# DLRM tower: pair products written straight into a padded layer-1 operand with folded triangle rows, a two-slot gather ring, and a reordered per-group schedule

A Trainium2 kernel in raw Bass, reviewed for correctness before it was run.

## The reference

~~~python
import numpy as np
import jax
import jax.numpy as jnp
def _softmax(x, axis=-1):
    return jax.nn.softmax(x, axis=axis)
def _gelu(x):
    return jax.nn.gelu(x, approximate=True)
def _silu(x):
    return jax.nn.silu(x)
def _sigmoid(x):
    return jax.nn.sigmoid(x)
def _layernorm(x, axis=-1, eps=1e-05):
    m = jnp.mean(x, axis=axis, keepdims=True)
    v = jnp.var(x, axis=axis, keepdims=True)
    return (x - m) / jnp.sqrt(v + eps)
def _scatter_add(tgt, idx, src, axis=0):
    return tgt.at[idx].add(src)
def _segment_sum(src, seg, n):
    return jax.ops.segment_sum(src, seg, n)
kernel_name = 'mk_dlrm_tower_d1_rec_r8_b0b5d6'
def setup_inputs(seed: int=0):
    np.random.seed(seed)
    _w = jnp.asarray
    def _rec_inputs():
        import jax
        import jax.numpy as jnp
        _tk = jax.random.key(seed)
        dense_ctx = jax.random.normal(jax.random.fold_in(_tk, 190), (2048, 16), jnp.float32)
        ids = jnp.stack([jax.random.randint(jax.random.fold_in(_tk, 200 + f), (2048,), 0, v, jnp.int32) for f, v in enumerate([1250, 125000, 12500, 1000, 1250, 1000, 1250, 1250, 1250, 1250, 12500, 1250, 1250, 1250, 12500, 12500, 12500, 1000, 12500, 12500, 1250, 1000, 12500, 1250, 1000, 1250, 1250])], axis=1)
        tbl_0 = 0.05 * jax.random.normal(jax.random.fold_in(_tk, 500 + 0), (1250, 128), jnp.float32)
        tbl_1 = 0.05 * jax.random.normal(jax.random.fold_in(_tk, 500 + 1), (125000, 128), jnp.float32)
        tbl_2 = 0.05 * jax.random.normal(jax.random.fold_in(_tk, 500 + 2), (12500, 128), jnp.float32)
        tbl_3 = 0.05 * jax.random.normal(jax.random.fold_in(_tk, 500 + 3), (1000, 128), jnp.float32)
        tbl_4 = 0.05 * jax.random.normal(jax.random.fold_in(_tk, 500 + 4), (1250, 128), jnp.float32)
        tbl_5 = 0.05 * jax.random.normal(jax.random.fold_in(_tk, 500 + 5), (1000, 128), jnp.float32)
        tbl_6 = 0.05 * jax.random.normal(jax.random.fold_in(_tk, 500 + 6), (1250, 128), jnp.float32)
        tbl_7 = 0.05 * jax.random.normal(jax.random.fold_in(_tk, 500 + 7), (1250, 128), jnp.float32)
        tbl_8 = 0.05 * jax.random.normal(jax.random.fold_in(_tk, 500 + 8), (1250, 128), jnp.float32)
        tbl_9 = 0.05 * jax.random.normal(jax.random.fold_in(_tk, 500 + 9), (1250, 128), jnp.float32)
        tbl_10 = 0.05 * jax.random.normal(jax.random.fold_in(_tk, 500 + 10), (12500, 128), jnp.float32)
        tbl_11 = 0.05 * jax.random.normal(jax.random.fold_in(_tk, 500 + 11), (1250, 128), jnp.float32)
        tbl_12 = 0.05 * jax.random.normal(jax.random.fold_in(_tk, 500 + 12), (1250, 128), jnp.float32)
        tbl_13 = 0.05 * jax.random.normal(jax.random.fold_in(_tk, 500 + 13), (1250, 128), jnp.float32)
        tbl_14 = 0.05 * jax.random.normal(jax.random.fold_in(_tk, 500 + 14), (12500, 128), jnp.float32)
        tbl_15 = 0.05 * jax.random.normal(jax.random.fold_in(_tk, 500 + 15), (12500, 128), jnp.float32)
        tbl_16 = 0.05 * jax.random.normal(jax.random.fold_in(_tk, 500 + 16), (12500, 128), jnp.float32)
        tbl_17 = 0.05 * jax.random.normal(jax.random.fold_in(_tk, 500 + 17), (1000, 128), jnp.float32)
        tbl_18 = 0.05 * jax.random.normal(jax.random.fold_in(_tk, 500 + 18), (12500, 128), jnp.float32)
        tbl_19 = 0.05 * jax.random.normal(jax.random.fold_in(_tk, 500 + 19), (12500, 128), jnp.float32)
        tbl_20 = 0.05 * jax.random.normal(jax.random.fold_in(_tk, 500 + 20), (1250, 128), jnp.float32)
        tbl_21 = 0.05 * jax.random.normal(jax.random.fold_in(_tk, 500 + 21), (1000, 128), jnp.float32)
        tbl_22 = 0.05 * jax.random.normal(jax.random.fold_in(_tk, 500 + 22), (12500, 128), jnp.float32)
        tbl_23 = 0.05 * jax.random.normal(jax.random.fold_in(_tk, 500 + 23), (1250, 128), jnp.float32)
        tbl_24 = 0.05 * jax.random.normal(jax.random.fold_in(_tk, 500 + 24), (1000, 128), jnp.float32)
        tbl_25 = 0.05 * jax.random.normal(jax.random.fold_in(_tk, 500 + 25), (1250, 128), jnp.float32)
        tbl_26 = 0.05 * jax.random.normal(jax.random.fold_in(_tk, 500 + 26), (1250, 128), jnp.float32)
        _rk = jax.random.fold_in(_tk, 7)
        W_top1 = 0.0521996 * jax.random.normal(jax.random.fold_in(_tk, 801), (367, 512), jnp.float32)
        W_top2 = 0.0441942 * jax.random.normal(jax.random.fold_in(_tk, 802), (512, 256), jnp.float32)
        W_top3 = 0.0625 * jax.random.normal(jax.random.fold_in(_tk, 803), (256, 1), jnp.float32)
        b_top1 = jnp.zeros((512,), jnp.float32)
        b_top2 = jnp.zeros((256,), jnp.float32)
        return (dense_ctx, ids, tbl_0, tbl_1, tbl_2, tbl_3, tbl_4, tbl_5, tbl_6, tbl_7, tbl_8, tbl_9, tbl_10, tbl_11, tbl_12, tbl_13, tbl_14, tbl_15, tbl_16, tbl_17, tbl_18, tbl_19, tbl_20, tbl_21, tbl_22, tbl_23, tbl_24, tbl_25, tbl_26, W_top1, b_top1, W_top2, b_top2, W_top3)
    dense_ctx, ids, tbl_0, tbl_1, tbl_2, tbl_3, tbl_4, tbl_5, tbl_6, tbl_7, tbl_8, tbl_9, tbl_10, tbl_11, tbl_12, tbl_13, tbl_14, tbl_15, tbl_16, tbl_17, tbl_18, tbl_19, tbl_20, tbl_21, tbl_22, tbl_23, tbl_24, tbl_25, tbl_26, W_top1, b_top1, W_top2, b_top2, W_top3 = _rec_inputs()
    def _L0_rec_setup():
        import jax, jax.numpy as jnp
        import numpy as np
        B, F, D = (2048, 27, 128)
        _TRIL_I, _TRIL_J = np.tril_indices(F, k=-1)
        key = jax.random.key(seed)
        features = jax.random.normal(key, (B, F, D), dtype=jnp.float32)
        return {'features': features}
    _L0_rec_all = _L0_rec_setup()
    _L0_rec_in = {k: v for k, v in _L0_rec_all.items() if k in ()}
    del _L0_rec_all
    return {'dense_ctx': dense_ctx, 'ids': ids, 'tbl_0': tbl_0, 'tbl_1': tbl_1, 'tbl_2': tbl_2, 'tbl_3': tbl_3, 'tbl_4': tbl_4, 'tbl_5': tbl_5, 'tbl_6': tbl_6, 'tbl_7': tbl_7, 'tbl_8': tbl_8, 'tbl_9': tbl_9, 'tbl_10': tbl_10, 'tbl_11': tbl_11, 'tbl_12': tbl_12, 'tbl_13': tbl_13, 'tbl_14': tbl_14, 'tbl_15': tbl_15, 'tbl_16': tbl_16, 'tbl_17': tbl_17, 'tbl_18': tbl_18, 'tbl_19': tbl_19, 'tbl_20': tbl_20, 'tbl_21': tbl_21, 'tbl_22': tbl_22, 'tbl_23': tbl_23, 'tbl_24': tbl_24, 'tbl_25': tbl_25, 'tbl_26': tbl_26, 'W_top1': W_top1, 'b_top1': b_top1, 'W_top2': W_top2, 'b_top2': b_top2, 'W_top3': W_top3}
def reference(dense_ctx, ids, tbl_0, tbl_1, tbl_2, tbl_3, tbl_4, tbl_5, tbl_6, tbl_7, tbl_8, tbl_9, tbl_10, tbl_11, tbl_12, tbl_13, tbl_14, tbl_15, tbl_16, tbl_17, tbl_18, tbl_19, tbl_20, tbl_21, tbl_22, tbl_23, tbl_24, tbl_25, tbl_26, W_top1, b_top1, W_top2, b_top2, W_top3):
    import jax
    import jax.numpy as jnp
    def _L0_rec_ref(features):
        import jax, jax.numpy as jnp
        import numpy as np
        B, F, D = (2048, 27, 128)
        _TRIL_I, _TRIL_J = np.tril_indices(F, k=-1)
        xactions = jnp.einsum('bfd,bgd->bfg', features, features)
        activations = xactions[:, _TRIL_I, _TRIL_J]
        return activations
    e = jnp.stack([tbl_0[ids[:, 0]], tbl_1[ids[:, 1]], tbl_2[ids[:, 2]], tbl_3[ids[:, 3]], tbl_4[ids[:, 4]], tbl_5[ids[:, 5]], tbl_6[ids[:, 6]], tbl_7[ids[:, 7]], tbl_8[ids[:, 8]], tbl_9[ids[:, 9]], tbl_10[ids[:, 10]], tbl_11[ids[:, 11]], tbl_12[ids[:, 12]], tbl_13[ids[:, 13]], tbl_14[ids[:, 14]], tbl_15[ids[:, 15]], tbl_16[ids[:, 16]], tbl_17[ids[:, 17]], tbl_18[ids[:, 18]], tbl_19[ids[:, 19]], tbl_20[ids[:, 20]], tbl_21[ids[:, 21]], tbl_22[ids[:, 22]], tbl_23[ids[:, 23]], tbl_24[ids[:, 24]], tbl_25[ids[:, 25]], tbl_26[ids[:, 26]]], axis=1)
    z = _L0_rec_ref(e)
    z = z.reshape(z.shape[0], -1)
    h = jnp.concatenate([z, dense_ctx], axis=1)
    h = jnp.maximum(h @ W_top1 + b_top1, 0.0)
    h = jnp.maximum(h @ W_top2 + b_top2, 0.0)
    y = h @ W_top3
    return y
_drawn_inputs = setup_inputs
def setup_inputs(seed=0):
    import zlib
    import numpy as np
    out = dict(_drawn_inputs(seed))
    spreads = {'b_top1': (0.0, 0.1), 'b_top2': (0.0, 0.1)}
    factors = {}
    for name, (base, spread) in spreads.items():
        noise = np.random.default_rng([zlib.crc32(name.encode()), seed]).standard_normal(out[name].shape)
        drawn = base * np.exp(spread * noise) if base else spread * noise
        out[name] = jnp.asarray(drawn.astype(out[name].dtype))
    for name, factor in factors.items():
        out[name] = (out[name] * factor).astype(out[name].dtype)
    return out
~~~

## The kernel before

This version passed the check below.

~~~python
from contextlib import ExitStack
import numpy as np
import concourse.bass as bass
from concourse import mybir
F32 = mybir.dt.float32
F32R = mybir.dt.float32r
I32 = mybir.dt.int32
U32 = mybir.dt.uint32
ALU = mybir.AluOpType
ACT = mybir.ActivationFunctionType
P = 128
BATCH = 2048
FEATURES = 27
DIM = 128
DENSE = 16
VOCAB = [1250, 125000, 12500, 1000, 1250, 1000, 1250, 1250, 1250, 1250, 12500, 1250, 1250, 1250,
         12500, 12500, 12500, 1000, 12500, 12500, 1250, 1000, 12500, 1250, 1000, 1250, 1250]
HIDDEN1, HIDDEN2 = 512, 256
N_HOT = 8
HOT = sorted(range(FEATURES), key=lambda f: (VOCAB[f], f))[:N_HOT]
COLD = [f for f in range(FEATURES) if f not in HOT]
N_COLD = len(COLD)
ORDER = COLD + HOT
HOT_ROWS = 125
HOT_CHUNKS = [VOCAB[f] // HOT_ROWS for f in HOT]
MAX_CHUNKS = max(HOT_CHUNKS)
CHUNK_AT = [sum(HOT_CHUNKS[:k]) for k in range(N_HOT)]
ALL_CHUNKS = sum(HOT_CHUNKS)
TILES = BATCH // P
GROUP_TILES = 2
COLS = GROUP_TILES * P
GROUPS = TILES // GROUP_TILES
ROW_RING = 4
HOT_RING = 2
STRIPS = 4
STRIP = COLS // STRIPS
PAIR_COLS = FEATURES - 1
BANK_ROWS = 16
PAIR_BANKS = STRIP // BANK_ROWS
PAIRS = FEATURES * (FEATURES - 1) // 2
IN1 = PAIRS + DENSE
K1 = [P, P, IN1 - 2 * P]
K2 = HIDDEN1 // P
M2 = HIDDEN2 // P
COLD_FILLS = [(t, c, min(4, N_COLD - c)) for t in range(GROUP_TILES) for c in range(0, N_COLD, 4)]
HOT_FILLS = [(k, min(2, N_HOT - k)) for k in range(0, N_HOT, 2)]
N_CF, N_HF = len(COLD_FILLS), len(HOT_FILLS)
TILE_CF = N_CF // GROUP_TILES
FILLS = N_CF + N_HF
FILL_RING = 4 if (2 * FILLS) % 4 == 0 else 3 if (2 * FILLS) % 3 == 0 else 2
LAYER1_AFTER, LAYER2_AFTER = N_HF - 2, N_HF - 1
def pair_pieces():
    for i in range(1, FEATURES):
        at, j = i * (i - 1) // 2, 0
        while j < i:
            n = min(i - j, P - (at + j) % P)
            yield i, j, n, (at + j) // P, (at + j) % P
            j += n
PIECES = list(pair_pieces())
MOVES = 2 * len(PIECES) + 1
def row_order():
    rows = []
    for i in range(1, FEATURES):
        for j in range(i):
            hi, lo = max(ORDER[i], ORDER[j]), min(ORDER[i], ORDER[j])
            rows.append(hi * (hi - 1) // 2 + lo)
    return rows + list(range(PAIRS, IN1))
def wait_count(engine, semaphore, count):
    if not isinstance(count, int) or count > 0:
        engine.wait_ge(semaphore, count)
def build(nc, ids, ids_hot, tables, dense, w1, w2, vectors_dram, out):
    with ExitStack() as ctx:
        def sb(name, shape, dtype=F32):
            return ctx.enter_context(nc.sbuf_tensor(name, shape, dtype))
        def sem(name):
            return ctx.enter_context(nc.semaphore(name))
        ids_sb = sb("ids_sb", [P, TILES * FEATURES], I32)
        index = sb("index", [P, ROW_RING, FEATURES], I32)
        rows = sb("rows", [P, ROW_RING, N_COLD, DIM])
        hot_ids = sb("hot_ids", [P, N_HOT, COLS], I32)
        table_hi = sb("table_hi", [P, ALL_CHUNKS, DIM], F32R)
        table_lo = sb("table_lo", [P, ALL_CHUNKS, DIM], F32R)
        one_hot = sb("one_hot", [P, HOT_RING, MAX_CHUNKS, COLS], F32R)
        row_id_int = sb("row_id_int", [P, 2, MAX_CHUNKS], I32)
        row_id = sb("row_id", [P, 2, MAX_CHUNKS])
        ident = sb("ident", [P, P])
        et = sb("et", [P, COLS, FEATURES])
        pairs = sb("pairs", [P, PAIR_COLS, P])
        zt = sb("zt", [P, len(K1), COLS])
        w1_sb = sb("w1_sb", [P, len(K1), HIDDEN1])
        w2_sb = sb("w2_sb", [P, K2, HIDDEN2])
        vectors = sb("vectors", [P, K2 + 2 * M2])
        b1_sb, b2_sb, w3_sb = vectors[:, 0:K2], vectors[:, K2:K2 + M2], vectors[:, K2 + M2:K2 + 2 * M2]
        h1 = sb("h1", [P, K2, COLS])
        h2 = sb("h2", [P, M2, COLS])
        y_sb = sb("y_sb", [P, TILES])
        raw_all = pairs[:, :, :].rearrange("p a b -> p (a b)")
        raw = [raw_all[:, s * MAX_CHUNKS * DIM:(s + 1) * MAX_CHUNKS * DIM] for s in range(2)]
        fill_ps = [ctx.enter_context(nc.psum_tensor(f"fill_ps{i}", [P, 512], F32)) for i in range(FILL_RING)]
        pair_ps = [ctx.enter_context(nc.psum_tensor(f"pair_ps{i}", [P, 512], F32)) for i in range(2)]
        mlp_ps = [ctx.enter_context(nc.psum_tensor(f"mlp_ps{i}", [P, 512], F32)) for i in range(2)]
        ids_in = sem("ids_in")
        index_ok = sem("index_ok")
        rows_in = [sem(f"rows_in{s}") for s in range(ROW_RING)]
        gather_tick = sem("gather_tick")
        hot_ids_in = [sem(f"hot_ids_in{k}") for k in range(N_HOT)]
        raw_in = [sem(f"raw_in{s}") for s in range(2)]
        hi_made = sem("hi_made")
        lo_made = sem("lo_made")
        hot_made = sem("hot_made")
        hot_used = sem("hot_used")
        consts = sem("consts")
        row_id_ok = sem("row_id_ok")
        cold_full = sem("cold_full")
        fill_moved = sem("fill_moved")
        pair_full = sem("pair_full")
        pair_moved_v = sem("pair_moved_v")
        pair_moved_a = sem("pair_moved_a")
        z_in = sem("z_in")
        w_in = sem("w_in")
        h1_full = sem("h1_full")
        h1_done = sem("h1_done")
        h2_full = sem("h2_full")
        h2_done = sem("h2_done")
        y_full = sem("y_full")
        y_done = sem("y_done")
        stored = sem("stored")
        N_W = len(K1) + 2
        block = ctx.enter_context(nc.Block())
        def periods(engine, period):
            period(0, 0)
            period(0, 1)
            with engine.Fori(1, GROUPS // 2) as turn:
                period(turn, 0)
                period(turn, 1)
        def is_first(turn, h):
            return isinstance(turn, int) and turn == 0 and h == 0
        def mlp_psum(m):
            return mlp_ps[m // 2][:, (m % 2) * COLS:(m % 2 + 1) * COLS]
        def load_hot_ids(engine, i):
            for k in range(N_HOT):
                engine.dma_start(hot_ids[0:HOT_ROWS, k, :],
                                 ids_hot[k:k + 1, bass.ds(i * COLS, COLS)].to_broadcast([HOT_ROWS, COLS])
                                 ).then_inc(hot_ids_in[k], 16)
        def move_pairs(engine, i, half, moved, copy):
            for bank in range(PAIR_BANKS):
                engine.wait_ge(pair_full, i * PAIR_BANKS + bank + 1)
                for b in range(2):
                    s = 2 * half + b
                    frm = pair_ps[bank % 2][32 * s:32 * s + PAIR_COLS, 0:BANK_ROWS * PAIR_COLS].rearrange(
                        "p (r g) -> p g r", r=BANK_ROWS)
                    at = b * STRIP + bank * BANK_ROWS
                    last = copy(pairs[32 * half:32 * half + PAIR_COLS, :, at:at + BANK_ROWS], frm)
                last.then_inc(moved, 1)
        @block.sync
        def _(sp):
            sp.dma_start(ids_sb[:, :], ids.rearrange("(p t) f -> p (t f)", t=TILES)).then_inc(ids_in, 16)
            for k, f in enumerate(HOT):
                wait_count(sp, lo_made, k - 1)
                sp.dma_start(raw[k % 2][0:HOT_ROWS, 0:HOT_CHUNKS[k] * DIM],
                             tables[f].rearrange("(p c) d -> p (c d)", p=HOT_ROWS)).then_inc(raw_in[k % 2], 16)
            def period(turn, h):
                i = 2 * turn + h
                wait_count(sp, h1_full, i)
                sp.dma_start(zt[K1[2] - DENSE:K1[2], 2, :], dense[:, bass.ds(i * COLS, COLS)]).then_inc(z_in, 16)
                sp.wait_ge(pair_moved_v, (i + 1) * PAIR_BANKS)
                sp.wait_ge(pair_moved_a, (i + 1) * PAIR_BANKS)
                for a, j, n, c, row in PIECES:
                    for half in range(2):
                        sp.dma_start(zt[row:row + n, c, half * P:(half + 1) * P],
                                     pairs[32 * half + j:32 * half + j + n, a - 1, :]).then_inc(z_in, 16)
            periods(sp, period)
            sp.wait_ge(y_done, GROUPS)
            sp.dma_start(out.rearrange("(p t) o -> p (t o)", t=TILES), y_sb[:, :]).then_inc(stored, 16)
            sp.wait_ge(stored, 16)
        @block.gpsimd
        def _(pool):
            nc.gpsimd.memset(ident[:, :], 0.0).then_inc(consts, 1)
            nc.gpsimd.iota(row_id_int[:, 0, :], pattern=[[1, MAX_CHUNKS]], base=0,
                           channel_multiplier=min(HOT_CHUNKS)).then_inc(consts, 1)
            nc.gpsimd.iota(row_id_int[:, 1, :], pattern=[[1, MAX_CHUNKS]], base=0,
                           channel_multiplier=MAX_CHUNKS).then_inc(consts, 1)
            pool.wait_ge(consts, 3)
            nc.gpsimd.affine_select(out=ident[:, :], in_=ident[:, :], compare_op=ALU.not_equal, fill=1.0, base=0,
                                    pattern=[[-1, P]], channel_multiplier=1).then_inc(consts, 1)
            pool.wait_ge(ids_in, 16)
            def period(turn, h):
                for t in range(GROUP_TILES):
                    s = h * GROUP_TILES + t
                    tile = turn * ROW_RING + s
                    if not isinstance(turn, int):
                        pool.wait_ge(cold_full, (tile - ROW_RING + 1) * TILE_CF)
                        pool.sem_inc(gather_tick, 1)
                    nc.gpsimd.tensor_copy(index[:, s, :], ids_sb[:, bass.ds(tile * FEATURES, FEATURES)]
                                          ).then_inc(index_ok, 1)
                    pool.wait_ge(index_ok, tile + 1)
                    if not isinstance(turn, int):
                        pool.sem_inc(gather_tick, 1)
                    for c, f in enumerate(COLD):
                        nc.gpsimd.indirect_dma_start(
                            out=rows[:, s, c, :], out_offset=None, in_=tables[f],
                            in_offset=bass.IndirectOffsetOnAxis(ap=index[:, s, f:f + 1].bitcast(U32), axis=0),
                        ).then_inc(rows_in[s], 16)
            periods(pool, period)
        @block.tensor
        def _(pe):
            def fill_bank(turn, h, n):
                wait_count(pe, fill_moved, (2 * turn + h) * FILLS + n + 1 - FILL_RING)
                return fill_ps[(h * FILLS + n) % FILL_RING]
            def transposes(turn, h, n0):
                for j, (t, c0, n) in enumerate(COLD_FILLS):
                    s = h * GROUP_TILES + t
                    if c0 == 0:
                        pe.wait_ge(rows_in[s], (turn + 1) * (16 * N_COLD))
                    bank = fill_bank(turn, h, n0 + j)
                    for c in range(n):
                        last = nc.tensor.transpose(bank[:, c * P:(c + 1) * P], rows[:, s, c0 + c, :], ident[:, :])
                    last.then_inc(cold_full, 1)
            def look_up(turn, h, n0, j):
                k0, n = HOT_FILLS[j]
                bank = fill_bank(turn, h, n0 + j)
                for k in range(k0, k0 + n):
                    if is_first(turn, h):
                        pe.wait_ge(hi_made, k + 1)
                        pe.wait_ge(lo_made, k + 1)
                    pe.wait_ge(hot_made, (2 * turn + h) * N_HOT + k + 1)
                    to = bank[:, (k - k0) * COLS:(k - k0 + 1) * COLS]
                    for c in range(HOT_CHUNKS[k]):
                        hot = one_hot[0:HOT_ROWS, (h * N_HOT + k) % HOT_RING, c, :]
                        nc.tensor.matmul(to, table_hi[0:HOT_ROWS, CHUNK_AT[k] + c, :], hot,
                                         start=(c == 0), stop=False)
                        last = nc.tensor.matmul(to, table_lo[0:HOT_ROWS, CHUNK_AT[k] + c, :], hot,
                                                start=False, stop=(c == HOT_CHUNKS[k] - 1))
                    last.then_inc(hot_used, 1)
            def layer1(i):
                pe.wait_ge(z_in, (i + 1) * (16 * MOVES))
                wait_count(pe, y_done, i)
                for m in range(K2):
                    for c, k in enumerate(K1):
                        last = nc.tensor.matmul(mlp_psum(m), w1_sb[0:k, c, m * P:(m + 1) * P], zt[0:k, c, :],
                                                start=(c == 0), stop=(c == len(K1) - 1))
                last.then_inc(h1_full, 1)
            def layer2(i):
                pe.wait_ge(h1_done, (i + 1) * K2)
                for m in range(M2):
                    for c in range(K2):
                        last = nc.tensor.matmul(mlp_psum(m), w2_sb[:, c, m * P:(m + 1) * P], h1[:, c, :],
                                                start=(c == 0), stop=(c == K2 - 1))
                last.then_inc(h2_full, 1)
            def layer3(i):
                pe.wait_ge(h2_done, (i + 1) * M2)
                for t in range(GROUP_TILES):
                    for c in range(M2):
                        last = nc.tensor.matmul(mlp_ps[1][:, t:t + 1], h2[:, c, t * P:(t + 1) * P],
                                                w3_sb[:, c:c + 1], start=(c == 0), stop=(c == M2 - 1))
                last.then_inc(y_full, 1)
            def all_pairs(i):
                pe.wait_ge(fill_moved, (i + 1) * FILLS)
                for bank in range(PAIR_BANKS):
                    wait_count(pe, pair_moved_v, i * PAIR_BANKS + bank - 1)
                    wait_count(pe, pair_moved_a, i * PAIR_BANKS + bank - 1)
                    for r in range(BANK_ROWS):
                        for strip in range(STRIPS):
                            row = strip * STRIP + bank * BANK_ROWS + r
                            last = nc.tensor.matmul(
                                pair_ps[bank % 2][32 * strip:32 * strip + PAIR_COLS, r * PAIR_COLS:(r + 1) * PAIR_COLS],
                                et[:, row, 0:FEATURES - 1], et[:, row, 1:FEATURES], start=True, stop=True)
                    last.then_inc(pair_full, 1)
            def period(turn, h):
                i = 2 * turn + h
                if is_first(turn, h):
                    for j in range(N_HF):
                        look_up(turn, h, 0, j)
                    transposes(turn, h, N_HF)
                else:
                    transposes(turn, h, 0)
                    for j in range(N_HF):
                        look_up(turn, h, N_CF, j)
                        if j == LAYER1_AFTER:
                            layer1(i - 1)
                        if j == LAYER2_AFTER:
                            layer2(i - 1)
                    layer3(i - 1)
                all_pairs(i)
            pe.wait_ge(consts, 4)
            pe.wait_ge(w_in, 16 * N_W)
            periods(pe, period)
            layer1(GROUPS - 1)
            layer2(GROUPS - 1)
            layer3(GROUPS - 1)
        @block.scalar
        def _(act):
            load_hot_ids(act, 0)
            for c, k in enumerate(K1):
                act.dma_start(w1_sb[0:k, c, :], w1[c * P:c * P + k, :]).then_inc(w_in, 16)
            act.dma_start(w2_sb[:, :, :], w2.rearrange("(c p) n -> p c n", p=P)).then_inc(w_in, 16)
            act.dma_start(vectors[:, :], vectors_dram).then_inc(w_in, 16)
            def bank(h, n):
                return fill_ps[(h * FILLS + n) % FILL_RING]
            def move_cold(turn, h, n0, j):
                t, c0, n = COLD_FILLS[j]
                act.wait_ge(cold_full, (2 * turn + h) * N_CF + j + 1)
                nc.scalar.copy(et[:, t * P:(t + 1) * P, c0:c0 + n].rearrange("p r f -> p f r"),
                               bank(h, n0 + j)[:, 0:n * P].rearrange("p (f r) -> p f r", f=n)).then_inc(fill_moved, 1)
            def move_hot(turn, h, n0, j):
                k0, n = HOT_FILLS[j]
                act.wait_ge(hot_used, (2 * turn + h) * N_HOT + k0 + n)
                f = N_COLD + k0
                nc.scalar.copy(et[:, :, f:f + n].rearrange("p r f -> p f r"),
                               bank(h, n0 + j)[:, 0:n * COLS].rearrange("p (f r) -> p f r", f=n)).then_inc(fill_moved, 1)
            def relu1(i):
                act.wait_ge(h1_full, i + 1)
                for m in range(K2):
                    nc.scalar.activation(h1[:, m, :], mlp_psum(m), ACT.Relu,
                                         bias=b1_sb[:, m:m + 1]).then_inc(h1_done, 1)
            def relu2(i):
                act.wait_ge(h2_full, i + 1)
                for m in range(M2):
                    nc.scalar.activation(h2[:, m, :], mlp_psum(m), ACT.Relu,
                                         bias=b2_sb[:, m:m + 1]).then_inc(h2_done, 1)
            def period(turn, h):
                i = 2 * turn + h
                if is_first(turn, h):
                    for j in range(N_HF):
                        move_hot(turn, h, 0, j)
                    for j in range(N_CF):
                        move_cold(turn, h, N_HF, j)
                else:
                    for j in range(N_CF):
                        move_cold(turn, h, 0, j)
                    for j in range(N_HF):
                        move_hot(turn, h, N_CF, j)
                        if j == LAYER1_AFTER:
                            relu1(i - 1)
                        if j == LAYER2_AFTER:
                            relu2(i - 1)
                act.wait_ge(hot_made, (i + 1) * N_HOT)
                load_hot_ids(act, i + 1)
                wait_count(act, z_in, i * (16 * MOVES))
                move_pairs(act, i, 1, pair_moved_a, nc.scalar.copy)
            act.wait_ge(w_in, 16 * N_W)
            periods(act, period)
            relu1(GROUPS - 1)
            relu2(GROUPS - 1)
        @block.vector
        def _(dve):
            dve.wait_ge(consts, 3)
            nc.vector.tensor_copy(row_id[:, :, :], row_id_int[:, :, :]).then_inc(row_id_ok, 1)
            dve.wait_ge(row_id_ok, 1)
            def cut_table(k):
                c0, c1 = CHUNK_AT[k], CHUNK_AT[k] + HOT_CHUNKS[k]
                dve.wait_ge(raw_in[k % 2], 16 * (k // 2 + 1))
                src = raw[k % 2][0:HOT_ROWS, 0:HOT_CHUNKS[k] * DIM].rearrange("p (c d) -> p c d", d=DIM)
                nc.vector.tensor_copy(table_hi[0:HOT_ROWS, c0:c1, :], src).then_inc(hi_made, 1)
                dve.wait_ge(hi_made, k + 1)
                nc.vector.tensor_tensor(table_lo[0:HOT_ROWS, c0:c1, :], src,
                                        table_hi[0:HOT_ROWS, c0:c1, :].bitcast(F32), ALU.subtract
                                        ).then_inc(lo_made, 1)
            def make_one_hot(turn, h, k):
                n = (2 * turn + h) * N_HOT + k
                dve.wait_ge(hot_ids_in[k], (2 * turn + h + 1) * 16)
                wait_count(dve, hot_used, n + 1 - HOT_RING)
                which = 0 if HOT_CHUNKS[k] == min(HOT_CHUNKS) else 1
                for c in range(HOT_CHUNKS[k]):
                    last = nc.vector.tensor_scalar(one_hot[0:HOT_ROWS, (h * N_HOT + k) % HOT_RING, c, :],
                                                   hot_ids[0:HOT_ROWS, k, :],
                                                   row_id[0:HOT_ROWS, which, c:c + 1], None, ALU.is_equal)
                last.then_inc(hot_made, 1)
            def output(i):
                dve.wait_ge(y_full, i + 1)
                nc.vector.tensor_scalar(y_sb[:, bass.ds(i * GROUP_TILES, GROUP_TILES)], mlp_ps[1][:, 0:GROUP_TILES],
                                        1.0, None, ALU.mult).then_inc(y_done, 1)
            def period(turn, h):
                i = 2 * turn + h
                for k in range(N_HOT):
                    if is_first(turn, h):
                        cut_table(k)
                    make_one_hot(turn, h, k)
                if not is_first(turn, h):
                    output(i - 1)
                wait_count(dve, z_in, i * (16 * MOVES))
                move_pairs(dve, i, 0, pair_moved_v, nc.vector.tensor_copy)
            periods(dve, period)
            output(GROUPS - 1)
            for k in range(N_HOT):
                dve.wait_ge(hot_ids_in[k], (GROUPS + 1) * 16)
def kernel(**inputs):
    import concourse.bacc as bacc
    from concourse.bass_utils import run_bass_kernel_spmd
    nc = bacc.Bacc("TRN2", target_bir_lowering=False, num_devices=1)
    arrays = {}
    def dram(name, array):
        array = np.ascontiguousarray(array)
        arrays[name] = array
        return nc.dram_tensor(name, array.shape, mybir.dt.from_np(array.dtype), kind="ExternalInput").ap()
    def by_tile(columns):
        n = columns.shape[1]
        return columns.reshape(P, TILES, n).transpose(2, 1, 0).reshape(n, BATCH)
    ids_np = np.asarray(inputs["ids"])
    hot_np = by_tile(ids_np[:, HOT])
    hot_np = np.concatenate([hot_np, hot_np[:, :COLS]], axis=1)
    ids = dram("ids_d", ids_np)
    ids_hot = dram("ids_hot_d", hot_np)
    tables = [dram(f"tbl_{f}_d", inputs[f"tbl_{f}"]) for f in range(FEATURES)]
    dense = dram("dense_d", by_tile(np.asarray(inputs["dense_ctx"])))
    w1 = dram("w1_d", np.asarray(inputs["W_top1"])[row_order()])
    w2 = dram("w2_d", inputs["W_top2"])
    vectors = dram("vectors_d", np.concatenate(
        [np.asarray(inputs[name]).reshape(-1, P).T for name in ("b_top1", "b_top2", "W_top3")], axis=1))
    out = nc.dram_tensor("out_d", (BATCH, 1), F32, kind="ExternalOutput").ap()
    build(nc, ids, ids_hot, tables, dense, w1, w2, vectors, out)
    result = run_bass_kernel_spmd(nc, [arrays], core_ids=[0])
    return result.results[0]["out_d"]
~~~

## The change

The change removes the separate `pairs` staging buffer and its more than fifty small DMAs per group. PSUM evacuation now writes pair products directly into `zt`, in 32-partition strips. Thirteen DMAs fold the short triangle rows (features 1 to 13) in behind the long ones (14 to 26), and `W_top1` is permuted and zero-padded on the host to match. The gather ring shrinks to two tiles, and one step list drives TensorE and ScalarE so that hot look-ups, transposes and the MLP layers interleave.

~~~diff
--- before.py
+++ after.py
@@ -29,43 +29,43 @@
 TILES = BATCH // P
 GROUP_TILES = 2
 COLS = GROUP_TILES * P
 GROUPS = TILES // GROUP_TILES
-ROW_RING = 4
 HOT_RING = 2
 STRIPS = 4
 STRIP = COLS // STRIPS
 PAIR_COLS = FEATURES - 1
 BANK_ROWS = 16
 PAIR_BANKS = STRIP // BANK_ROWS
+TILE_FILLS = [(c, min(4, N_COLD - c)) for c in range(0, N_COLD, 4)]
+HOT_FILLS = [(k, min(2, N_HOT - k)) for k in range(0, N_HOT, 2)]
+N_TF, N_HF = len(TILE_FILLS), len(HOT_FILLS)
+FILLS = GROUP_TILES * N_TF + N_HF
+FILL_RING = 4 if (2 * FILLS) % 4 == 0 else 3 if (2 * FILLS) % 3 == 0 else 2
+FIRST_ORDER = [("hot", j) for j in range(N_HF)] + [("tile", 0), ("tile", 1)]
+ORDER_OF_STEPS = ([("hot", 0), ("hot", 1), ("tile", 0)] + [("hot", j) for j in range(2, N_HF - 1)]
+                  + [("layer", 1), ("hot", N_HF - 1), ("layer", 2), ("tile", 1), ("layer", 3)])
 PAIRS = FEATURES * (FEATURES - 1) // 2
-IN1 = PAIRS + DENSE
-K1 = [P, P, IN1 - 2 * P]
+HALF = PAIR_COLS // 2
+SIDE = -(-(HALF + 1) // STRIPS)
+K1 = [min(P, 32 * HALF + DENSE - c * P) for c in range(SIDE)]
 K2 = HIDDEN1 // P
 M2 = HIDDEN2 // P
-COLD_FILLS = [(t, c, min(4, N_COLD - c)) for t in range(GROUP_TILES) for c in range(0, N_COLD, 4)]
-HOT_FILLS = [(k, min(2, N_HOT - k)) for k in range(0, N_HOT, 2)]
-N_CF, N_HF = len(COLD_FILLS), len(HOT_FILLS)
-TILE_CF = N_CF // GROUP_TILES
-FILLS = N_CF + N_HF
-FILL_RING = 4 if (2 * FILLS) % 4 == 0 else 3 if (2 * FILLS) % 3 == 0 else 2
-LAYER1_AFTER, LAYER2_AFTER = N_HF - 2, N_HF - 1
-def pair_pieces():
-    for i in range(1, FEATURES):
-        at, j = i * (i - 1) // 2, 0
-        while j < i:
-            n = min(i - j, P - (at + j) % P)
-            yield i, j, n, (at + j) // P, (at + j) % P
-            j += n
-PIECES = list(pair_pieces())
-MOVES = 2 * len(PIECES) + 1
-def row_order():
-    rows = []
-    for i in range(1, FEATURES):
-        for j in range(i):
-            hi, lo = max(ORDER[i], ORDER[j]), min(ORDER[i], ORDER[j])
-            rows.append(hi * (hi - 1) // 2 + lo)
-    return rows + list(range(PAIRS, IN1))
+MOVES = HALF + 1
+def place(i):
+    n = i - 1 if i <= HALF else i - 1 - HALF
+    return n % STRIPS, n // STRIPS + (SIDE if i <= HALF else 0)
+def contraction_rows():
+    def pair(i, j):
+        hi, lo = max(ORDER[i], ORDER[j]), min(ORDER[i], ORDER[j])
+        return hi * (hi - 1) // 2 + lo
+    rows = [None] * (SIDE * P)
+    for i in range(HALF + 1, FEATURES):
+        strip, chunk = place(i)
+        at, low = chunk * P + 32 * strip, FEATURES - i
+        rows[at:at + FEATURES] = [pair(i, j) for j in range(i)] + [pair(low, j) for j in range(low)]
+    rows[32 * HALF:32 * HALF + DENSE] = range(PAIRS, PAIRS + DENSE)
+    return rows
 def wait_count(engine, semaphore, count):
     if not isinstance(count, int) or count > 0:
         engine.wait_ge(semaphore, count)
 def build(nc, ids, ids_hot, tables, dense, w1, w2, vectors_dram, out):
@@ -74,35 +74,33 @@
             return ctx.enter_context(nc.sbuf_tensor(name, shape, dtype))
         def sem(name):
             return ctx.enter_context(nc.semaphore(name))
         ids_sb = sb("ids_sb", [P, TILES * FEATURES], I32)
-        index = sb("index", [P, ROW_RING, FEATURES], I32)
-        rows = sb("rows", [P, ROW_RING, N_COLD, DIM])
+        index = sb("index", [P, GROUP_TILES, FEATURES], I32)
+        rows = sb("rows", [P, GROUP_TILES, N_COLD, DIM])
         hot_ids = sb("hot_ids", [P, N_HOT, COLS], I32)
         table_hi = sb("table_hi", [P, ALL_CHUNKS, DIM], F32R)
         table_lo = sb("table_lo", [P, ALL_CHUNKS, DIM], F32R)
         one_hot = sb("one_hot", [P, HOT_RING, MAX_CHUNKS, COLS], F32R)
         row_id_int = sb("row_id_int", [P, 2, MAX_CHUNKS], I32)
         row_id = sb("row_id", [P, 2, MAX_CHUNKS])
         ident = sb("ident", [P, P])
         et = sb("et", [P, COLS, FEATURES])
-        pairs = sb("pairs", [P, PAIR_COLS, P])
-        zt = sb("zt", [P, len(K1), COLS])
         w1_sb = sb("w1_sb", [P, len(K1), HIDDEN1])
         w2_sb = sb("w2_sb", [P, K2, HIDDEN2])
         vectors = sb("vectors", [P, K2 + 2 * M2])
         b1_sb, b2_sb, w3_sb = vectors[:, 0:K2], vectors[:, K2:K2 + M2], vectors[:, K2 + M2:K2 + 2 * M2]
-        h1 = sb("h1", [P, K2, COLS])
-        h2 = sb("h2", [P, M2, COLS])
         y_sb = sb("y_sb", [P, TILES])
-        raw_all = pairs[:, :, :].rearrange("p a b -> p (a b)")
-        raw = [raw_all[:, s * MAX_CHUNKS * DIM:(s + 1) * MAX_CHUNKS * DIM] for s in range(2)]
+        work = sb("work", [P, 2 * SIDE + K2 + M2, COLS])
+        zt, h1, h2 = work[:, 0:2 * SIDE, :], work[:, 2 * SIDE:2 * SIDE + K2, :], work[:, 2 * SIDE + K2:, :]
+        work_flat = work[:, :, :].rearrange("p a b -> p (a b)")
+        raw = [work_flat[:, s * MAX_CHUNKS * DIM:(s + 1) * MAX_CHUNKS * DIM] for s in range(2)]
         fill_ps = [ctx.enter_context(nc.psum_tensor(f"fill_ps{i}", [P, 512], F32)) for i in range(FILL_RING)]
         pair_ps = [ctx.enter_context(nc.psum_tensor(f"pair_ps{i}", [P, 512], F32)) for i in range(2)]
         mlp_ps = [ctx.enter_context(nc.psum_tensor(f"mlp_ps{i}", [P, 512], F32)) for i in range(2)]
         ids_in = sem("ids_in")
         index_ok = sem("index_ok")
-        rows_in = [sem(f"rows_in{s}") for s in range(ROW_RING)]
+        rows_in = [sem(f"rows_in{s}") for s in range(GROUP_TILES)]
         gather_tick = sem("gather_tick")
         hot_ids_in = [sem(f"hot_ids_in{k}") for k in range(N_HOT)]
         raw_in = [sem(f"raw_in{s}") for s in range(2)]
         hi_made = sem("hi_made")
@@ -115,8 +113,9 @@
         fill_moved = sem("fill_moved")
         pair_full = sem("pair_full")
         pair_moved_v = sem("pair_moved_v")
         pair_moved_a = sem("pair_moved_a")
+        zt_clear = sem("zt_clear")
         z_in = sem("z_in")
         w_in = sem("w_in")
         h1_full = sem("h1_full")
         h1_done = sem("h1_done")
@@ -124,16 +123,21 @@
         h2_done = sem("h2_done")
         y_full = sem("y_full")
         y_done = sem("y_done")
         stored = sem("stored")
-        N_W = len(K1) + 2
+        N_W = 3
         block = ctx.enter_context(nc.Block())
         def periods(engine, period):
             period(0, 0)
             period(0, 1)
             with engine.Fori(1, GROUPS // 2) as turn:
                 period(turn, 0)
                 period(turn, 1)
+        def steps(turn, h):
+            n = 0
+            for kind, j in FIRST_ORDER if is_first(turn, h) else ORDER_OF_STEPS:
+                yield (kind, j), n
+                n += {"hot": 1, "tile": N_TF, "layer": 0}[kind]
         def is_first(turn, h):
             return isinstance(turn, int) and turn == 0 and h == 0
         def mlp_psum(m):
             return mlp_ps[m // 2][:, (m % 2) * COLS:(m % 2 + 1) * COLS]
@@ -141,17 +145,20 @@
             for k in range(N_HOT):
                 engine.dma_start(hot_ids[0:HOT_ROWS, k, :],
                                  ids_hot[k:k + 1, bass.ds(i * COLS, COLS)].to_broadcast([HOT_ROWS, COLS])
                                  ).then_inc(hot_ids_in[k], 16)
-        def move_pairs(engine, i, half, moved, copy):
+        def move_pairs(engine, i, strips, moved, copy):
+            zt_halves = zt.rearrange("p (half c) b -> p half c b", half=2)
             for bank in range(PAIR_BANKS):
                 engine.wait_ge(pair_full, i * PAIR_BANKS + bank + 1)
-                for b in range(2):
-                    s = 2 * half + b
+                for s in strips:
                     frm = pair_ps[bank % 2][32 * s:32 * s + PAIR_COLS, 0:BANK_ROWS * PAIR_COLS].rearrange(
-                        "p (r g) -> p g r", r=BANK_ROWS)
-                    at = b * STRIP + bank * BANK_ROWS
-                    last = copy(pairs[32 * half:32 * half + PAIR_COLS, :, at:at + BANK_ROWS], frm)
+                        "p (r half g) -> p half g r", r=BANK_ROWS, half=2)
+                    at = s * STRIP + bank * BANK_ROWS
+                    for q in range(STRIPS):
+                        n = len(range(q, HALF, STRIPS))
+                        last = copy(zt_halves[32 * q:32 * q + PAIR_COLS, :, 0:n, at:at + BANK_ROWS],
+                                    frm[:, :, q:HALF:STRIPS, :])
                 last.then_inc(moved, 1)
         @block.sync
         def _(sp):
             sp.dma_start(ids_sb[:, :], ids.rearrange("(p t) f -> p (t f)", t=TILES)).then_inc(ids_in, 16)
@@ -160,16 +167,18 @@
                 sp.dma_start(raw[k % 2][0:HOT_ROWS, 0:HOT_CHUNKS[k] * DIM],
                              tables[f].rearrange("(p c) d -> p (c d)", p=HOT_ROWS)).then_inc(raw_in[k % 2], 16)
             def period(turn, h):
                 i = 2 * turn + h
+                if is_first(turn, h):
+                    sp.wait_ge(zt_clear, 1)
                 wait_count(sp, h1_full, i)
-                sp.dma_start(zt[K1[2] - DENSE:K1[2], 2, :], dense[:, bass.ds(i * COLS, COLS)]).then_inc(z_in, 16)
+                sp.dma_start(zt[32:32 + DENSE, SIDE - 1, :], dense[:, bass.ds(i * COLS, COLS)]).then_inc(z_in, 16)
                 sp.wait_ge(pair_moved_v, (i + 1) * PAIR_BANKS)
                 sp.wait_ge(pair_moved_a, (i + 1) * PAIR_BANKS)
-                for a, j, n, c, row in PIECES:
-                    for half in range(2):
-                        sp.dma_start(zt[row:row + n, c, half * P:(half + 1) * P],
-                                     pairs[32 * half + j:32 * half + j + n, a - 1, :]).then_inc(z_in, 16)
+                for low in range(1, HALF + 1):
+                    (q0, c0), (q1, c1) = place(low), place(FEATURES - low)
+                    sp.dma_start(zt[32 * q1 + FEATURES - low:32 * q1 + FEATURES, c1, :],
+                                 zt[32 * q0:32 * q0 + low, c0, :]).then_inc(z_in, 16)
             periods(sp, period)
             sp.wait_ge(y_done, GROUPS)
             sp.dma_start(out.rearrange("(p t) o -> p (t o)", t=TILES), y_sb[:, :]).then_inc(stored, 16)
             sp.wait_ge(stored, 16)
@@ -185,41 +194,40 @@
                                     pattern=[[-1, P]], channel_multiplier=1).then_inc(consts, 1)
             pool.wait_ge(ids_in, 16)
             def period(turn, h):
                 for t in range(GROUP_TILES):
-                    s = h * GROUP_TILES + t
-                    tile = turn * ROW_RING + s
+                    i = 2 * turn + h
+                    tile = i * GROUP_TILES + t
+                    if not is_first(turn, h):
+                        pool.wait_ge(cold_full, (i - 1) * (GROUP_TILES * N_TF) + (t + 1) * N_TF)
                     if not isinstance(turn, int):
-                        pool.wait_ge(cold_full, (tile - ROW_RING + 1) * TILE_CF)
                         pool.sem_inc(gather_tick, 1)
-                    nc.gpsimd.tensor_copy(index[:, s, :], ids_sb[:, bass.ds(tile * FEATURES, FEATURES)]
+                    nc.gpsimd.tensor_copy(index[:, t, :], ids_sb[:, bass.ds(tile * FEATURES, FEATURES)]
                                           ).then_inc(index_ok, 1)
                     pool.wait_ge(index_ok, tile + 1)
                     if not isinstance(turn, int):
                         pool.sem_inc(gather_tick, 1)
                     for c, f in enumerate(COLD):
                         nc.gpsimd.indirect_dma_start(
-                            out=rows[:, s, c, :], out_offset=None, in_=tables[f],
-                            in_offset=bass.IndirectOffsetOnAxis(ap=index[:, s, f:f + 1].bitcast(U32), axis=0),
-                        ).then_inc(rows_in[s], 16)
+                            out=rows[:, t, c, :], out_offset=None, in_=tables[f],
+                            in_offset=bass.IndirectOffsetOnAxis(ap=index[:, t, f:f + 1].bitcast(U32), axis=0),
+                        ).then_inc(rows_in[t], 16)
             periods(pool, period)
         @block.tensor
         def _(pe):
             def fill_bank(turn, h, n):
                 wait_count(pe, fill_moved, (2 * turn + h) * FILLS + n + 1 - FILL_RING)
                 return fill_ps[(h * FILLS + n) % FILL_RING]
-            def transposes(turn, h, n0):
-                for j, (t, c0, n) in enumerate(COLD_FILLS):
-                    s = h * GROUP_TILES + t
-                    if c0 == 0:
-                        pe.wait_ge(rows_in[s], (turn + 1) * (16 * N_COLD))
+            def transpose_tile(turn, h, n0, t):
+                pe.wait_ge(rows_in[t], (2 * turn + h + 1) * (16 * N_COLD))
+                for j, (c0, n) in enumerate(TILE_FILLS):
                     bank = fill_bank(turn, h, n0 + j)
                     for c in range(n):
-                        last = nc.tensor.transpose(bank[:, c * P:(c + 1) * P], rows[:, s, c0 + c, :], ident[:, :])
+                        last = nc.tensor.transpose(bank[:, c * P:(c + 1) * P], rows[:, t, c0 + c, :], ident[:, :])
                     last.then_inc(cold_full, 1)
             def look_up(turn, h, n0, j):
                 k0, n = HOT_FILLS[j]
-                bank = fill_bank(turn, h, n0 + j)
+                bank = fill_bank(turn, h, n0)
                 for k in range(k0, k0 + n):
                     if is_first(turn, h):
                         pe.wait_ge(hi_made, k + 1)
                         pe.wait_ge(lo_made, k + 1)
@@ -267,21 +275,15 @@
                                 et[:, row, 0:FEATURES - 1], et[:, row, 1:FEATURES], start=True, stop=True)
                     last.then_inc(pair_full, 1)
             def period(turn, h):
                 i = 2 * turn + h
-                if is_first(turn, h):
-                    for j in range(N_HF):
-                        look_up(turn, h, 0, j)
-                    transposes(turn, h, N_HF)
-                else:
-                    transposes(turn, h, 0)
-                    for j in range(N_HF):
-                        look_up(turn, h, N_CF, j)
-                        if j == LAYER1_AFTER:
-                            layer1(i - 1)
-                        if j == LAYER2_AFTER:
-                            layer2(i - 1)
-                    layer3(i - 1)
+                for (kind, j), n0 in steps(turn, h):
+                    if kind == "hot":
+                        look_up(turn, h, n0, j)
+                    elif kind == "tile":
+                        transpose_tile(turn, h, n0, j)
+                    else:
+                        (layer1, layer2, layer3)[j - 1](i - 1)
                 all_pairs(i)
             pe.wait_ge(consts, 4)
             pe.wait_ge(w_in, 16 * N_W)
             periods(pe, period)
@@ -290,25 +292,25 @@
             layer3(GROUPS - 1)
         @block.scalar
         def _(act):
             load_hot_ids(act, 0)
-            for c, k in enumerate(K1):
-                act.dma_start(w1_sb[0:k, c, :], w1[c * P:c * P + k, :]).then_inc(w_in, 16)
+            act.dma_start(w1_sb[:, :, :], w1.rearrange("(c p) n -> p c n", p=P)).then_inc(w_in, 16)
             act.dma_start(w2_sb[:, :, :], w2.rearrange("(c p) n -> p c n", p=P)).then_inc(w_in, 16)
             act.dma_start(vectors[:, :], vectors_dram).then_inc(w_in, 16)
             def bank(h, n):
                 return fill_ps[(h * FILLS + n) % FILL_RING]
-            def move_cold(turn, h, n0, j):
-                t, c0, n = COLD_FILLS[j]
-                act.wait_ge(cold_full, (2 * turn + h) * N_CF + j + 1)
-                nc.scalar.copy(et[:, t * P:(t + 1) * P, c0:c0 + n].rearrange("p r f -> p f r"),
-                               bank(h, n0 + j)[:, 0:n * P].rearrange("p (f r) -> p f r", f=n)).then_inc(fill_moved, 1)
+            def move_tile(turn, h, n0, t):
+                for j, (c0, n) in enumerate(TILE_FILLS):
+                    act.wait_ge(cold_full, (2 * turn + h) * (GROUP_TILES * N_TF) + t * N_TF + j + 1)
+                    nc.scalar.copy(et[:, t * P:(t + 1) * P, c0:c0 + n].rearrange("p r f -> p f r"),
+                                   bank(h, n0 + j)[:, 0:n * P].rearrange("p (f r) -> p f r", f=n)
+                                   ).then_inc(fill_moved, 1)
             def move_hot(turn, h, n0, j):
                 k0, n = HOT_FILLS[j]
                 act.wait_ge(hot_used, (2 * turn + h) * N_HOT + k0 + n)
-                f = N_COLD + k0
-                nc.scalar.copy(et[:, :, f:f + n].rearrange("p r f -> p f r"),
-                               bank(h, n0 + j)[:, 0:n * COLS].rearrange("p (f r) -> p f r", f=n)).then_inc(fill_moved, 1)
+                nc.scalar.copy(et[:, :, N_COLD + k0:N_COLD + k0 + n].rearrange("p r f -> p f r"),
+                               bank(h, n0)[:, 0:n * COLS].rearrange("p (f r) -> p f r", f=n)
+                               ).then_inc(fill_moved, 1)
             def relu1(i):
                 act.wait_ge(h1_full, i + 1)
                 for m in range(K2):
                     nc.scalar.activation(h1[:, m, :], mlp_psum(m), ACT.Relu,
@@ -319,26 +321,20 @@
                     nc.scalar.activation(h2[:, m, :], mlp_psum(m), ACT.Relu,
                                          bias=b2_sb[:, m:m + 1]).then_inc(h2_done, 1)
             def period(turn, h):
                 i = 2 * turn + h
-                if is_first(turn, h):
-                    for j in range(N_HF):
-                        move_hot(turn, h, 0, j)
-                    for j in range(N_CF):
-                        move_cold(turn, h, N_HF, j)
-                else:
-                    for j in range(N_CF):
-                        move_cold(turn, h, 0, j)
-                    for j in range(N_HF):
-                        move_hot(turn, h, N_CF, j)
-                        if j == LAYER1_AFTER:
-                            relu1(i - 1)
-                        if j == LAYER2_AFTER:
-                            relu2(i - 1)
+                for (kind, j), n0 in steps(turn, h):
+                    if kind == "hot":
+                        move_hot(turn, h, n0, j)
+                    elif kind == "tile":
+                        move_tile(turn, h, n0, j)
+                    elif j < 3:
+                        (relu1, relu2)[j - 1](i - 1)
                 act.wait_ge(hot_made, (i + 1) * N_HOT)
                 load_hot_ids(act, i + 1)
-                wait_count(act, z_in, i * (16 * MOVES))
-                move_pairs(act, i, 1, pair_moved_a, nc.scalar.copy)
+                if is_first(turn, h):
+                    act.wait_ge(zt_clear, 1)
+                move_pairs(act, i, (2, 3), pair_moved_a, nc.scalar.copy)
             act.wait_ge(w_in, 16 * N_W)
             periods(act, period)
             relu1(GROUPS - 1)
             relu2(GROUPS - 1)
@@ -377,10 +373,12 @@
                         cut_table(k)
                     make_one_hot(turn, h, k)
                 if not is_first(turn, h):
                     output(i - 1)
-                wait_count(dve, z_in, i * (16 * MOVES))
-                move_pairs(dve, i, 0, pair_moved_v, nc.vector.tensor_copy)
+                if is_first(turn, h):
+                    nc.vector.memset(zt[:, 0:SIDE, :], 0.0).then_inc(zt_clear, 1)
+                    dve.wait_ge(zt_clear, 1)
+                move_pairs(dve, i, (0, 1), pair_moved_v, nc.vector.tensor_copy)
             periods(dve, period)
             output(GROUPS - 1)
             for k in range(N_HOT):
                 dve.wait_ge(hot_ids_in[k], (GROUPS + 1) * 16)
@@ -402,9 +400,13 @@
     ids = dram("ids_d", ids_np)
     ids_hot = dram("ids_hot_d", hot_np)
     tables = [dram(f"tbl_{f}_d", inputs[f"tbl_{f}"]) for f in range(FEATURES)]
     dense = dram("dense_d", by_tile(np.asarray(inputs["dense_ctx"])))
-    w1 = dram("w1_d", np.asarray(inputs["W_top1"])[row_order()])
+    w1_np = np.zeros((SIDE * P, HIDDEN1), np.float32)
+    for row, source in enumerate(contraction_rows()):
+        if source is not None:
+            w1_np[row] = inputs["W_top1"][source]
+    w1 = dram("w1_d", w1_np)
     w2 = dram("w2_d", inputs["W_top2"])
     vectors = dram("vectors_d", np.concatenate(
         [np.asarray(inputs[name]).reshape(-1, P).T for name in ("b_top1", "b_top2", "W_top3")], axis=1))
     out = nc.dram_tensor("out_d", (BATCH, 1), F32, kind="ExternalOutput").ap()
~~~

## The check

The check is the build for the chip, then a run in the instruction-level simulator with its race detector on. The run must end, and the outputs must be finite and agree with the reference within bounds. The ways it can end:

A. it passes
B. a data race: two accesses to the same memory (SBUF, PSUM or DRAM) that nothing orders, a PSUM bank conflict among them
C. a semaphore race: a wait that different increments can meet, or an increment or clear that is not ordered with a wait and can change what the wait sees
D. deadlock or hang: instructions wait on each other for ever, whether the build finds the cycle, the simulator stops, or the run times out
E. NaN or inf turns up in an output or on the way
F. wrong values: finite, but they differ from the reference by more than the check allows
G. a read of memory that was never written or still holds another tile's data, or an access out of bounds
H. the build refuses the kernel: no space, an operand or instruction that the hardware rules do not allow, or a check of the builder such as low-precision accumulation
I. the chip stops the program with an error

## The review, before the run

**Riskiest place: the layout of `zt`.** Three pieces of code must agree on it: `place()`, used by `contraction_rows()` and the SP DMAs; `move_pairs`; and `layer1`.

`all_pairs` multiplies `et[:, row, 0:FEATURES - 1]` by `et[:, row, 1:FEATURES]`. PSUM partition j, column g therefore holds e_j·e_(g+1), so i = g+1. The old code agrees, since it read `pairs[... + j, a - 1, :]`.

- `move_pairs` views the columns as `"p (r half g) -> p half g r"` with half=2, so g runs over 13. Half 0 is i = 1..13 and half 1 is i = 14..26.
- The destination is `zt.rearrange("p (half c) b -> p half c b", half=2)` over 8 chunks. Half 0 is chunks 0..3 and half 1 is chunks 4..7.
- The copy keeps the half axis in place, so **i = 1..13 lands in chunks 0..3 and i = 14..26 in chunks 4..7**.
- `place(i)` returns `n // STRIPS + (SIDE if i <= HALF else 0)`: **i = 1..13 in chunks 4..7 and i = 14..26 in chunks 0..3**. That is the opposite.

Worked case: `place(14)` is (0, 0), and the host weights for rows 0..13 there are pair(14, j). `zt[0:26, 0]` actually holds e_j·e_1, including the self product at j=1. The DMA for low=1 reads `place(1)` = (0, 4), which holds e_j·e_14, and writes row 26 of the strip at chunk 3. Nothing later swaps the halves back, because `layer1` contracts chunks 0..3 as they stand.

Size of the error:
- A true pair product has std about 0.05²·√128 ≈ 0.028. The 351 of them add about 0.027 to a pre-activation, beside about 0.21 from the dense columns and 0.1 from the bias.
- The wrong layout feeds 13 self products of about 0.32, giving √13·0.32·0.052 ≈ 0.06, plus mismatched pairs of about 0.04.
- The layer-1 error is roughly 0.07 against 0.24. It is finite and far above rounding.

**Checked and found safe**
- Sizes: SBUF is about 177 KB per partition; PSUM is 4+2+2 = 8 banks. K1 = [128, 128, 128, 48], and the dense rows at 416..431 match `zt[32:48, 3]`. `move_pairs` never writes chunk 3 at q=1.
- Uninitialised rows: the memset covers chunks 0..3, including rows 27..31. Row 26 always comes from a DMA. The DMA sources in chunks 4..7 are written first.
- `zt` reuse: `move_pairs(i)` waits on `pair_full`, raised after `layer1(i-1)` in TensorE order. `layer1(i-1)` waited for all of `z_in` (14·16 per group). Dense(i) waits for `h1_full` ≥ i.
- `raw` aliases `zt` and part of `h1`. The memset follows the last `cut_table` on VectorE, all raw DMAs have been waited on by then, and ScalarE and SP wait for `zt_clear`.
- Two-slot `rows` and `index`: Pool waits for `cold_full` ≥ (i-1)·10 + (t+1)·5, exactly the previous use of that slot. `rows_in[t]` counts 304 per group.
- Fill ring: 14 fills per group, and 28 % 4 = 0. TensorE and ScalarE walk the same `steps`, and each bank waits for the fill four earlier.
- Order: hot0, hot1, tile0, hot2, layer1, hot3, layer2, tile1, layer3 has no cycle. ScalarE's `relu1` and `relu2` sit at the matching steps, and `y_done` comes from the previous VectorE period.
- PSUM quadrants: VectorE reads strips 0–1 and ScalarE strips 2–3 of a pair bank. The Trainium skill's PSUM page allows different quadrants of one bank at once.
- Copy patterns have three free dimensions. The `q:HALF:STRIPS` slices give 4, 3, 3, 3 columns and match the destination's `0:n`.
- `w_in` is 3·16 with three DMAs.

The least trusted place is the half axis in `move_pairs` against `place()`. No ordering fault was found that would stop the run before the comparison.

Chances: A 3%, B 2%, C 1%, D 1%, E 1%, F 88%, G 1%, H 2%, I 1%.

Forecast: F

## The result

The version gave wrong values.

~~~text
output 0 (2048, 1): relative error 2.685e-01 (under 2e-2 is asked for); farthest at (1165, 0): 0.13562701642513275 for 0.023312726989388466
~~~

## The repair

A later version passed the same check. Against the failing version:

~~~diff
--- before.py
+++ after.py
@@ -53,7 +53,7 @@
 MOVES = HALF + 1
 def place(i):
     n = i - 1 if i <= HALF else i - 1 - HALF
-    return n % STRIPS, n // STRIPS + (SIDE if i <= HALF else 0)
+    return n % STRIPS, n // STRIPS
 def contraction_rows():
     def pair(i, j):
         hi, lo = max(ORDER[i], ORDER[j]), min(ORDER[i], ORDER[j])
@@ -91,7 +91,8 @@
         b1_sb, b2_sb, w3_sb = vectors[:, 0:K2], vectors[:, K2:K2 + M2], vectors[:, K2 + M2:K2 + 2 * M2]
         y_sb = sb("y_sb", [P, TILES])
         work = sb("work", [P, 2 * SIDE + K2 + M2, COLS])
-        zt, h1, h2 = work[:, 0:2 * SIDE, :], work[:, 2 * SIDE:2 * SIDE + K2, :], work[:, 2 * SIDE + K2:, :]
+        low_cols, zt = work[:, 0:SIDE, :], work[:, SIDE:2 * SIDE, :]
+        h1, h2 = work[:, 2 * SIDE:2 * SIDE + K2, :], work[:, 2 * SIDE + K2:, :]
         work_flat = work[:, :, :].rearrange("p a b -> p (a b)")
         raw = [work_flat[:, s * MAX_CHUNKS * DIM:(s + 1) * MAX_CHUNKS * DIM] for s in range(2)]
         fill_ps = [ctx.enter_context(nc.psum_tensor(f"fill_ps{i}", [P, 512], F32)) for i in range(FILL_RING)]
@@ -147,7 +148,7 @@
                                  ids_hot[k:k + 1, bass.ds(i * COLS, COLS)].to_broadcast([HOT_ROWS, COLS])
                                  ).then_inc(hot_ids_in[k], 16)
         def move_pairs(engine, i, strips, moved, copy):
-            zt_halves = zt.rearrange("p (half c) b -> p half c b", half=2)
+            to = work[:, 0:2 * SIDE, :].rearrange("p (half c) b -> p half c b", half=2)
             for bank in range(PAIR_BANKS):
                 engine.wait_ge(pair_full, i * PAIR_BANKS + bank + 1)
                 for s in strips:
@@ -156,7 +157,7 @@
                     at = s * STRIP + bank * BANK_ROWS
                     for q in range(STRIPS):
                         n = len(range(q, HALF, STRIPS))
-                        last = copy(zt_halves[32 * q:32 * q + PAIR_COLS, :, 0:n, at:at + BANK_ROWS],
+                        last = copy(to[32 * q:32 * q + PAIR_COLS, :, 0:n, at:at + BANK_ROWS],
                                     frm[:, :, q:HALF:STRIPS, :])
                 last.then_inc(moved, 1)
         @block.sync
@@ -177,7 +178,7 @@
                 for low in range(1, HALF + 1):
                     (q0, c0), (q1, c1) = place(low), place(FEATURES - low)
                     sp.dma_start(zt[32 * q1 + FEATURES - low:32 * q1 + FEATURES, c1, :],
-                                 zt[32 * q0:32 * q0 + low, c0, :]).then_inc(z_in, 16)
+                                 low_cols[32 * q0:32 * q0 + low, c0, :]).then_inc(z_in, 16)
             periods(sp, period)
             sp.wait_ge(y_done, GROUPS)
             sp.dma_start(out.rearrange("(p t) o -> p (t o)", t=TILES), y_sb[:, :]).then_inc(stored, 16)
@@ -375,7 +376,8 @@
                 if not is_first(turn, h):
                     output(i - 1)
                 if is_first(turn, h):
-                    nc.vector.memset(zt[:, 0:SIDE, :], 0.0).then_inc(zt_clear, 1)
+                    dve.wait_ge(lo_made, N_HOT)
+                    nc.vector.memset(zt, 0.0).then_inc(zt_clear, 1)
                     dve.wait_ge(zt_clear, 1)
                 move_pairs(dve, i, (0, 1), pair_moved_v, nc.vector.tensor_copy)
             periods(dve, period)
~~~

## Which parts matter

Each of these was run through the same check:

- only the part of the repair at lines 56 to 56 (from `return n % STRIPS, n // STRIPS + (SIDE if i <= HALF else 0)`) of the failing version: gave wrong values, as before
- only the part of the repair at lines 94 to 94 (from `zt, h1, h2 = work[:, 0:2 * SIDE, :], work[:, 2 * SIDE:2 * SIDE + K2, :`) of the failing version: was refused by the build ("IndexError: index 4 for dimension 1 is out of range [0, 4) for [128, 4, 256]. Note bass does not support negative indexing. /   line 163, in build: @block.sync /   line 182, in _: periods(sp, period)")
- only the part of the repair at lines 378 to 378 (from `nc.vector.memset(zt[:, 0:SIDE, :], 0.0).then_inc(zt_clear, 1)`) of the failing version: gave wrong values, as before
- the repair without its part at lines 56 to 56 (from `return n % STRIPS, n // STRIPS + (SIDE if i <= HALF else 0)`) of the failing version: was refused by the build ("IndexError: index 4 for dimension 1 is out of range [0, 4) for [128, 4, 256]. Note bass does not support negative indexing. /   line 163, in build: @block.sync /   line 182, in _: periods(sp, period)")
- the repair without its part at lines 180 to 180 (from `zt[32 * q0:32 * q0 + low, c0, :]).then_inc(z_in, 16)`) of the failing version: gave wrong values, as before
- the repair without its part at lines 378 to 378 (from `nc.vector.memset(zt[:, 0:SIDE, :], 0.0).then_inc(zt_clear, 1)`) of the failing version: failed with a data race ("RaceCondition: Single-core race (core 0) / WRITE(work) without proper synchronization with prior op READ(work) which is DVE instruction #77, but this WRITE is only synchronized with DVE instructions through #76. / Prior Instruction I-3474 : DVE TensorTensor wait:S[hi_made]>=8 out=[dt.float32r@table_lo_set+7680:[[8960, 125], [1, 1280]]] in=[dt.float32@work_set+1280:[[3584, 125], [1, 1280]], dt.float32@table_hi_set+7680:[[8960, 125], [1, 1280]]] op=AluOpType.subtract  update:S[lo_made]++1")

## Why

**The fault.** The code that writes the pair products and the code that describes where they are use opposite halves of `zt`.

- `all_pairs` puts e_j·e_(g+1) at PSUM partition j, column g. `move_pairs` reads columns as `"p (r half g) -> p half g r"` with half=2. Half 0 is therefore i = 1..13 and half 1 is i = 14..26.
- It writes to `zt.rearrange("p (half c) b -> p half c b", half=2)`. That `zt` is `work[:, 0:2 * SIDE, :]`, eight chunks, and the copy keeps the half axis. So i = 1..13 goes to chunks 0..3 and i = 14..26 to chunks 4..7.
- `place` returns `n // STRIPS + (SIDE if i <= HALF else 0)`, which says the reverse. The host weights and the folding DMAs follow `place`.
- `layer1` contracts `zt[0:k, c, :]` for c = 0..3, the half that holds i = 1..13.

`place(14)` is (0, 0), and the weights there expect pair(14, j) in rows 0..13. Those rows hold e_j·e_1, with e_1·e_1 among them. The DMA for low=13 reads `place(13)` = (0, 7), which holds e_j·e_26, and writes it to rows 14..26 of that strip as though it were pair(13, j).

Each of the 13 columns is shifted by 13 features, and each brings in one self product of about 128·0.05² = 0.32. A true pair product has a spread of about 0.028. Every address is in range and written, so the run ends with finite values and relative error 2.685e-01.

**What the repair does.** It keeps the order that `move_pairs` writes and brings the readers to it.

- `low_cols, zt = work[:, 0:SIDE, :], work[:, SIDE:2 * SIDE, :]` makes `zt`, and so `layer1` and the dense DMA, mean the half that holds i = 14..26.
- `place` returns only `n // STRIPS`, an index inside either half.
- The folding DMAs read `low_cols[32 * q0:32 * q0 + low, c0, :]`.
- `move_pairs` views `work[:, 0:2 * SIDE, :]` through `to`, because `zt` no longer covers both halves. The physical destination is unchanged.

This cures the layout.

**What the runs of parts decide.**

- The change to `place` alone gave wrong values, since `layer1` still contracts the wrong half.
- The split of `work` alone, and the repair without the `place` line, were refused with `index 4 for dimension 1 is out of range [0, 4)`. `place(1)` still gives chunk 4, and the view that the folding DMA reads, `zt` in the first run and `low_cols` in the second, has only four chunks.
- The repair without the `low_cols` source gave wrong values, since the folds then copy from the half with i = 14..26.
- So the `place` line and the `low_cols` source are each needed beside the split. The repair without the split was not run, but `low_cols` is defined there. The two `move_pairs` lines were not run apart.

**The memset part** has nothing to do with the wrong values: alone, it left them. It is needed because the split moves the cleared region.

- The old memset covered elements 0..1023 of each `work` row. The last `cut_table`, k=7, reads `raw[1]`, elements 1280..2559, which does not overlap.
- The new `zt` is elements 1024..2047, which does overlap.
- Of its own table-cutting work, VectorE has waited for nothing later than `hi_made` ≥ 8, the copy just before that subtract. Hence the reported race, with the memset "only synchronized with DVE instructions through #76". `dve.wait_ge(lo_made, N_HOT)` closes it. Writing `zt` in place of `zt[:, 0:SIDE, :]` changes no address after the split.

**Not settled.** No run splits the error between misplaced pairs and self products, and none derives the value at (1165, 0).

## On a chip

Yes. Host weights and on-chip operand disagree by construction, so a chip that executed these instructions should also return finite wrong scores; nothing in this fault would raise an error. This rests on the code and the simulator's values; no chip run is shown.

## The review in hindsight

The review named the cause and the letter. The deciding step was to derive which features each half holds on the writing side, set it beside `place()`, and follow `place(14)` to real products. It also checked that "Nothing later swaps the halves back".

One safe line rested on a weak reason: "The memset follows the last `cut_table` on VectorE". Program order on VectorE is not enough for the race detector. The repair without its `lo_made` wait failed for exactly that: the k=7 subtract was not yet synchronised.

The failing version escaped for two other reasons that the review did not work out. The memset range, elements 0..1023, does not reach `raw[1]`, which starts at 1280. The last `raw[0]` reader, k=6, lies before the copy that the `hi_made` ≥ 8 wait covers. Both can be read from `raw` and `cut_table`.

## What to carry to other kernels

When a layout is stated twice, once as a rearranged view that writes and once as an index function for weights or DMAs, carry one concrete element through both and compare the chunk numbers. This swap of halves stayed in bounds and finite, so here only the comparison with the reference caught it.

When a buffer that reuses another's memory is moved, recompute the overlaps in elements and look again at same-engine order. Moving the cleared region here called for a wait that covers the last reader, or an explicit drain.
